# Vision transformer layer with patch tokenizer, spiking attention and routed expert feed-forward

A Trainium2 kernel in raw Bass, and a series of changes to it. Each change is traced through the code, then its result is given.

The kernel keeps one layer of 592 tokens (`TOK`) in on-chip memory as five tiles of up to 128 tokens, and gives each engine its own block of instructions, ordered against the other blocks by counted semaphores. In the expert part the tensor engine runs `first`, `second` and `turn_back` for the eight experts, with PSUM banks 0 to 3 for the hidden layer, 4 and 5 for the sum, and 6 and 7 for the transposed result. The scalar engine applies `relu` and `statistics`, the vector engine runs `close_sum` and `finish`, which writes `z`, and the pool engine stages weights with `prepare` and sums `z` into `acc` with `add`. Two scalar copies first fill `acc` from banks 6 and 7; the first raises `acc_ok` and the second raises `z_ok`, so both counts run one ahead of the adds and the finishes. The vector engine makes the last additions tile by tile, and each one releases an output DMA through `out_ok`.

## The inputs

The reference program's inputs, by name, type and shape:

~~~text
x: float32 [16, 96, 96, 3]
cls_tok: float32 [1, 1, 128]
L0_tok_conv_w: float32 [16, 16, 15, 128]
L0_tok_conv_b: float32 [128]
L0_tok_gamma: float32 [128]
L0_tok_beta: float32 [128]
L0_tok_dense_w: float32 [128, 128]
L0_tok_dense_b: float32 [128]
L0_attn_Wqkv: float32 [384, 128]
L0_attn_gamma: float32 [384]
L0_attn_beta: float32 [384]
L0_attn_Wproj: float32 [128, 128]
L0_attn_bproj: float32 [128]
L0_ffn_router_w: float32 [128, 8]
L0_ffn_w1: float32 [8, 128, 512]
L0_ffn_b1: float32 [8, 512]
L0_ffn_w2: float32 [8, 512, 128]
L0_ffn_b2: float32 [8, 128]
L0_ffn_gamma: float32 [8, 128]
L0_ffn_beta: float32 [8, 128]
~~~

## The kernel

This version passes the check below. Parts that the changes do not touch are left out, as marked.

~~~python
from contextlib import ExitStack
import numpy as np
import concourse.bass as bass
from concourse import mybir
F32 = mybir.dt.float32
BF16 = mybir.dt.bfloat16
ALU = mybir.AluOpType
ACT = mybir.ActivationFunctionType
AX = mybir.AxisListType
B, IMG, CH, PATCH, D = 16, 96, 3, 16, 128
SIDE = IMG // PATCH
NP = SIDE * SIDE
NT = NP + 1
TOK = B * NT
PTOK = B * NP
TILES = -(-TOK // 128)
PAD = TILES * 128
HEADS, HD = 8, 16
E, F = 8, 512
FT = F // 128
BANK = 512
CUTS = ((0, BANK), (BANK, TOK))
PCUTS = ((0, BANK), (BANK, PTOK))
XROW = (IMG + 2) * CH
RNE = float(2 ** 23)
TIE = float(2 ** -22)
CAP = 4.0
V_B1, V_B2, V_CONVB, V_TG, V_TB, V_DENSEB, V_AG, V_AB, V_BPROJ, V_CLS, NV = 0, 32, 40, 41, 42, 43, 44, 47, 50, 51, 52
C_ID, C_CENTRE, C_NOT_LAST, C_NOT_FIRST, C_EVEN, C_ODD, C_RANK, C_TOP, C_BOTTOM, C_EPS, C_KEEP, CN = \
    0, 128, 256, 257, 258, 259, 260, 268, 269, 270, 273, 275
EPS = (1e-3, 1e-5, 1e-6)
# ... lines 32 to 47 left out
class Steps:
    def __init__(self, eng, sem):
        self.eng, self.sem, self.n = eng, sem, 0
    def mark(self, ins):
        self.n += 1
        ins.then_inc(self.sem, 1)
    def wait(self):
        self.eng.wait_ge(self.sem, self.n)
    def then(self, ins):
        self.mark(ins)
        self.wait()
def vit_layer(nc, consts, x, cls_tok, conv_w, conv_b, tok_g, tok_b, dense_w, dense_b, wqkv, attn_g, attn_b,
              wproj, bproj, router_w, w1, b1, w2, b2, ffn_g, ffn_b, out):
    with ExitStack() as ctx:
        def sb(name, shape, dt=F32):
            return ctx.enter_context(nc.sbuf_tensor(name, shape, dt))
        def sem(name):
            return ctx.enter_context(nc.semaphore(name))
# ... lines 66 to 78 left out
        XT = sb("XT", [128, 8, PTOK])
# ... lines 80 to 98 left out
        H = sb("H", [128, B, NT])
# ... lines 100 to 103 left out
        wpart = sb("wpart", [128, 3, 5, D], BF16)
        spk = sb("spk", [128, TOK])
        spk2 = sb("spk2", [128, TOK])
        xs = sb("xs", [128, TOK], BF16)
        bnst = sb("bnst", [128, 3, 2, 6])
        bnmv = sb("bnmv", [128, 3, 2])
# ... lines 110 to 113 left out
        wsh_room = wsh[:, :, :, :].rearrange("p s m n -> p (s m n)")
        pre = xt_room[:, 0:3 * TOK].rearrange("p (k n) -> p k n", k=3)
        pre2 = wsh_room[:, 0:3 * TOK].rearrange("p (k n) -> p k n", k=3)
        qe = sb("qe", [128, 2, TOK], BF16)
        kvs = sb("kvs", [128, 2, PAD], BF16)
        vtok = sb("vtok", [128, B // 2, D], BF16)
        A = sb("A", [128, 4, B // 2, 2 * NT], BF16)
        av0 = sb("av0", [128, 4, 4, NT])
        av = sb("av", [128, B, NT])
        av2 = sb("av2", [128, TOK])
        os_ = sb("os", [128, TOK], BF16)
        X3 = sb("X3", [128, PAD])
        rw = sb("rw", [128, E])
        L = sb("L", [128, TILES, E])
        g = [sb(f"g{i}", [128, TILES, E]) for i in range(7)]
        gs = sb("gs", [128, 6, TILES])
        W8 = sb("W8", [128, TILES, E])
        wT = sb("wT", [E, PAD])
        fb = sb("fb", [E, D])
        gbc = sb("gbc", [128, E, D])
        w1r = sb("w1r", [128, E, F])
        w2r = sb("w2r", [128, E, FT, D])
        w2m = sb("w2m", [128, E, FT])
        w1s = sb("w1s", [128, 2, F])
        w2s = sb("w2s", [128, 2, FT, D])
        hs = xt_room[:, 3 * TOK:3 * TOK + FT * TOK].rearrange("p (f n) -> p f n", f=FT)
        ysum = sb("ysum", [128, PAD])
        junk = sb("junk", [128, TILES, 128], BF16)
        b1s = sb("b1s", [128, 2, FT])
        ssq = sb("ssq", [128, TILES])
        f_s = sb("f_s", [128, 6, TILES])
        frw = sb("frw", [128, TILES])
        z = sb("z", [128, TILES, D])
        acc = sb("acc", [128, TILES, D])
        PS = ctx.enter_context(nc.psum_tensor("PS", [128, 8, BANK], F32))
        def wide(bank, cols):
            return PS[:, bank:bank + 2, :].rearrange("p b n -> p (b n)")[:, 0:cols]
        def tile5(bank, t, rows=128):
            return PS[0:rows, bank + t // 4, (t % 4) * 128:(t % 4) * 128 + 128]
        s_cst, s_x, s_vec = sem("s_cst"), [sem("s_x0"), sem("s_x1")], sem("s_vec")
        s_halo_rows = sem("s_halo_rows")
        s_w = [sem(f"s_shift{i}") for i in range(5)]
        s_whalo, s_wt, s_dw, s_rw, s_w1, s_w2, s_gb = (sem(n) for n in
                                                      ("s_whalo", "s_wt", "s_dw", "s_rw", "s_w1", "s_w2", "s_gb"))
        pads = sem("pads")
        wpads = sem("wpads")
        tails = sem("tails")
        halo_ok = sem("halo_ok")
        px_act, px_dve = sem("px_act"), sem("px_dve")
        xt_ps, xt_act, xt_dve = sem("xt_ps"), sem("xt_act"), sem("xt_dve")
        small_ps, small_sb = sem("small_ps"), sem("small_sb")
        wk_ok, conv_ps, y_ok, sq_ok = sem("wk_ok"), sem("conv_ps"), sem("y_ok"), sem("sq_ok")
        dense_ok = sem("dense_ok")
        var_ps, v_ok, root_ok, diag_ok, bc_ps = sem("var_ps"), sem("v_ok"), sem("root_ok"), sem("diag_ok"), sem("bc_ps")
        t_ps, t_sb = sem("t_ps"), sem("t_sb")
        h0_ok, h_ok = sem("h0_ok"), sem("h_ok")
        wparts_ok, xs_ok = sem("wparts_ok"), sem("xs_ok")
        qkv_ps, bn_var, bn_root, bn_ok, pre_ok, spike_ok = (sem(n) for n in
                                                            ("qkv_ps", "bn_var", "bn_root", "bn_ok", "pre_ok", "spike_ok"))
        vt_ps, vt_sb, sc_ps, sc_sb, av_ps, os_ok = (sem(n) for n in
                                                    ("vt_ps", "vt_sb", "sc_ps", "sc_sb", "av_ps", "os_ok"))
        proj_ps, h2_ok, x3_ok = sem("proj_ps"), sem("h2_ok"), sem("x3_ok")
        h2t_ps, lg_ps, lg_sb, gap, gexp, gate_ok, wT_ps, wT_sb = (sem(n) for n in (
            "h2t_ps", "lg_ps", "lg_sb", "gap", "gexp", "gate_ok", "wT_ps", "wT_sb"))
        w2m_ok, w1_slot, w2_slot, b1_slot, out_ok, z_last = sem("w2m_ok"), sem("b1_slot"), sem("z_last"), sem("w1_slot"), sem("w2_slot"), sem("out_ok")
        g_ps, relu_ok, mm2_done, ysum_ok, turn_ps, ssq_ok, froot, z_ok, acc_ok, fch, ffac = (sem(n) for n in (
            "g_ps", "relu_ok", "mm2_done", "ysum_ok", "turn_ps", "ssq_ok", "froot", "z_ok", "acc_ok", "fch", "ffac"))
        beta_ps, beta_sb, s_out = sem("beta_ps"), sem("beta_sb"), sem("s_out")
        dve_own, pool_own, act_own = sem("dve_own"), sem("pool_own"), sem("act_own")
        def gather(copy, k):
            m, c = k // 3, k % 3
            pix = xin[:, 1 + 8 * m:9 + 8 * m, CH:CH + IMG * CH].rearrange("p r (j w c) -> p j r w c", w=PATCH, c=CH)
            return copy(own_px[:, k, :, :].rearrange("p j (r w) -> p j r w", w=PATCH), pix[:, :, :, :, c])
        block = ctx.enter_context(nc.Block())
        @block.sync
        def _(sp):
            nc.sync.dma_start(cst[:, :], consts).then_inc(s_cst, 16)
            bands = x.rearrange("b (i r) w c -> (b i) r (w c)", r=PATCH)
            sp.wait_ge(pads, 3)
            for m in range(2):
                nc.sync.dma_start(xin[:, 1 + 8 * m:9 + 8 * m, CH:CH + IMG * CH],
                                  bands[:, 8 * m:8 * m + 8, :]).then_inc(s_x[m], 16)
            nc.sync.dma_start(xin[1:96, 0, CH:CH + IMG * CH], bands[0:95, PATCH - 1, :]).then_inc(s_halo_rows, 16)
            nc.sync.dma_start(xin[0:95, PATCH + 1, CH:CH + IMG * CH], bands[1:96, 0, :]).then_inc(s_halo_rows, 16)
            wq = conv_w.rearrange("i j c d -> (i j) (c d)")
            sp.wait_ge(wpads, 4)
            for s, step in ((0, 0), (1, 1), (2, -1), (3, PATCH), (4, -PATCH)):
                cols = slice(3 * s * D, (3 * s + 3) * D)
                if step == 0:
                    nc.sync.dma_start(wsh[:, 0, :, :], wq[:, cols].rearrange("(m q) n -> q m n", m=2)).then_inc(s_w[s], 16)
                    continue
                for m in range(2):
                    lo, hi = max(0, 128 * m + step), min(256, 128 * m + 128 + step)
                    nc.sync.dma_start(wsh[lo - step - 128 * m:hi - step - 128 * m, s, m, :],
                                      wq[lo:hi, cols]).then_inc(s_w[s], 16)
            nc.sync.dma_start(wt[:, 0:3, :], wqkv.rearrange("(k p) c -> p k c", p=128)).then_inc(s_wt, 16)
            nc.sync.dma_start(wt[:, 3, :], wproj).then_inc(s_wt, 16)
            nc.sync.dma_start(dw[:, :], dense_w).then_inc(s_dw, 16)
            nc.sync.dma_start(rw[:, :], router_w).then_inc(s_rw, 16)
            nc.sync.dma_start(w2r[:, :, :, :], w2.rearrange("e (f p) d -> p e f d", p=128)).then_inc(s_w2, 16)
            nc.sync.dma_start(w1r[:, :, :], w1.rearrange("e p f -> p e f")).then_inc(s_w1, 16)
            nc.sync.dma_start(gbc[:, :, :].rearrange("p e d -> p (e d)"),
                              ffn_g.rearrange("e d -> (e d)").partition_broadcast(128)).then_inc(s_gb, 16)
            nc.sync.dma_start(fb[:, :], ffn_b).then_inc(s_gb, 16)
            rows = out.rearrange("b n d -> (b n) d")
            for t in range(TILES):
                sp.wait_ge(out_ok, t + 1)
                n = min(128, TOK - 128 * t)
                nc.sync.dma_start(rows[128 * t:128 * t + n, :], acc[0:n, t, :]).then_inc(s_out, 16)
            sp.wait_ge(s_out, 16 * TILES)
        @block.gpsimd
        def _(pool):
# ... lines 226 to 243 left out
            xw = xin[:, :, :].rearrange("p r (w c) -> p r w c", c=CH)
            pool.wait_ge(wpads, 4)
            pool.wait_ge(s_cst, 16)
            pool.wait_ge(s_x[0], 16)
            pool.wait_ge(s_x[1], 16)
            for side, col in ((0, 0), (1, PATCH + 1)):
                for c in range(CH):
# ... lines 251 to 253 left out
                    ).then_inc(halo_ok, 1)
            pool.wait_ge(s_halo_rows, 32)
            for side, row, mask in ((2, 0, C_TOP), (3, PATCH + 1, C_BOTTOM)):
                for c in range(CH):
                    nc.gpsimd.tensor_scalar(
                        halo[:, :, c, side, :],
                        xw[:, row, 1:IMG + 1, c].rearrange("p (j w) -> p j w", w=PATCH),
                        cst[0:96, mask:mask + 1], None, ALU.mult).then_inc(halo_ok, 1)
            pool.wait_ge(small_sb, 2)
            pool.wait_ge(tails, 8)
            nc.gpsimd.tensor_scalar(H[:, :, 0], sq[:, 0:B], 0.0, vecT[:, V_CLS:V_CLS + 1], ALU.mult, ALU.add).then_inc(h_ok, 1)
            nc.gpsimd.tensor_scalar(Hc[:, :, 0], sq[:, 0:B], 0.0, vecC[:, V_CLS:V_CLS + 1], ALU.mult, ALU.add).then_inc(h_ok, 1)
            def prepare(e, slot):
                nc.gpsimd.tensor_copy(w1s[:, slot, :], w1r[:, bass.ds(e, 1), :].rearrange("p o f -> p (o f)")).then_inc(w1_slot, 1)
                nc.gpsimd.tensor_tensor(w2s[:, slot, :, :], w2r[:, bass.ds(e, 1), :, :].rearrange("p o f d -> p (o f) d"),
                                        w2m[:, bass.ds(e, 1), :].rearrange("p o f -> p (o f)").unsqueeze(2).to_broadcast([128, FT, D]),
                                        ALU.subtract).then_inc(w2_slot, 1)
                nc.gpsimd.tensor_copy(b1s[:, slot, :], vecT[:, bass.ds(e * FT + V_B1, FT)]).then_inc(b1_slot, 1)
            def add(e):
                pool.wait_ge(z_ok, e + 2)
                nc.gpsimd.tensor_tensor(acc[:, :, :], acc[:, :, :], z[:, :, :], ALU.add).then_inc(acc_ok, 1)
            pool.wait_ge(s_w1, 16)
            pool.wait_ge(w2m_ok, 1)
            prepare(0, 0)
            prepare(1, 1)
            pool.wait_ge(z_ok, 1)
            with pool.Fori(0, E // 2 - 1) as i:
                for slot in range(2):
                    pool.wait_ge(mm2_done, i * (2 * FT) + (slot + 1) * FT)
                    prepare(i * 2 + (slot + 2), slot)
                    pool.wait_ge(acc_ok, i * 2 + (slot + 1))
                    add(i * 2 + slot)
            pool.wait_ge(acc_ok, E - 1)
            add(E - 2)
        @block.tensor
        def _(pe):
            pe.wait_ge(s_cst, 16)
            pe.wait_ge(s_vec, 160)
            nc.tensor.transpose(PS[:, 4, 0:NV], vec[0:NV, :], ident[0:NV, 0:NV]).then_inc(small_ps, 1)
            def turn(k, half):
                n = 2 * k + half
                if n >= 4:
                    pe.wait_ge(xt_act if half == 0 else xt_dve, n // 2 - 1)
                for j in range(3):
                    pj = 3 * half + j
# ... lines 299 to 306 left out
            for k in range(6):
                pe.wait_ge(px_act if k % 3 == 0 else px_dve, 1 + k // 3 if k % 3 == 0 else k - k // 3)
                for half in range(2):
                    turn(k, half)
            pe.wait_ge(small_sb, 1)
            nc.tensor.matmul(PS[:, 4, 128:128 + NV], centre, vecT[:, :], start=True, stop=True).then_inc(small_ps, 1)
            pe.wait_ge(halo_ok, 12)
            for k in (6, 7):
                for half in range(2):
                    turn(k, half)
            for k in range(8):
                if k == 2:
                    pe.wait_ge(s_wt, 32)
                    for v in range(4):
                        mm = nc.tensor.transpose(PS[:, 5, 128 * v:128 * v + 128], wt[:, v, :], ident)
                    mm.then_inc(small_ps, 1)
                    pe.wait_ge(s_dw, 16)
                    pe.wait_ge(small_sb, 2)
                    nc.tensor.matmul(PS[:, 4, 200:201], dw[:, :], vecT[:, V_TB:V_TB + 1], start=True, stop=True).then_inc(small_ps, 1)
                    pe.wait_ge(small_sb, 4)
                    nc.tensor.matmul(PS[:, 4, 202:203], centre, c0[:, 0:1], start=True, stop=True).then_inc(small_ps, 1)
                pe.wait_ge(wk_ok, k + 1)
                pe.wait_ge(xt_act, k + 1)
                pe.wait_ge(xt_dve, k + 1)
                rows = 128 if k < 7 else 64
                for n, (a, b) in enumerate(PCUTS):
                    mm = nc.tensor.matmul(PS[:, 6 + n, 0:b - a], wkc[0:rows, k, :], XT[0:rows, k, a:b],
                                          start=(k == 0), stop=(k == 7))
            mm.then_inc(conv_ps, 1)
            def squares(n, bank):
                pe.wait_ge(sq_ok, n)
                for t in range(TILES):
                    mm = nc.tensor.matmul(PS[:, bank, t:t + 1], sq[:, 128 * t:128 * t + 128], ones[:, :], start=True, stop=True)
                mm.then_inc(var_ps, 1)
            def spread(n, bank):
                pe.wait_ge(diag_ok, n)
                for t in range(TILES):
                    mm = nc.tensor.matmul(tile5(bank, t), twos[:, :], diag[:, t, :], start=True, stop=True)
                mm.then_inc(bc_ps, 1)
            pe.wait_ge(y_ok, 1)
            pe.wait_ge(dense_ok, 2)
            for v in range(2):
                for n, (a, b) in enumerate(PCUTS):
                    mm = nc.tensor.matmul(PS[:, 2 * v + n, 0:b - a], dwg[:, v, :], ysb[:, a:b], start=True, stop=True)
                mm.then_inc(t_ps, 1)
            squares(1, 6)
            pe.wait_ge(small_sb, 5)
            spread(1, 4)
            squares(2, 6)
# ... lines 356 to 364 left out
            def scores(rnd, banks):
                for p in range(4):
                    pr = 4 * rnd + p
                    for half in range(2):
                        col = NT * (2 * pr + half)
                        for hp in range(4):
                            mm = nc.tensor.matmul(
                                PS[64 * half:64 * half + 64, banks[hp], 2 * NT * p:2 * NT * p + 2 * NT],
                                kvs[32 * hp:32 * hp + 32, 0, col:col + 64], qe[32 * hp:32 * hp + 32, :, col:col + NT],
                                start=True, stop=True)
                mm.then_inc(sc_ps, 1)
            pe.wait_ge(spike_ok, 3)
# ... lines 377 to 388 left out
            for rnd in range(2):
                pe.wait_ge(sc_sb, rnd + 1)
                for p in range(4):
                    pr = 4 * rnd + p
                    for half in range(2):
                        rows = slice(64 * half, 64 * half + NT)
                        for hp in range(4):
                            mm = nc.tensor.matmul(
                                PS[32 * hp:32 * hp + 32, 2 * rnd + half, 2 * NT * p:2 * NT * p + 2 * NT],
                                vtok[rows, pr, 32 * hp:32 * hp + 32], A[rows, hp, pr, :], start=True, stop=True)
                mm.then_inc(av_ps, 1)
            pe.wait_ge(os_ok, 1)
# ... lines 401 to 409 left out
            for t in range(TILES):
                n = min(128, TOK - 128 * t)
                mm = nc.tensor.transpose(tile5(6, t, n), H[:, :, :].rearrange("p b n -> p (b n)")[:, 128 * t:128 * t + n], ident)
            mm.then_inc(h2t_ps, 1)
            pe.wait_ge(x3_ok, 1)
            pe.wait_ge(s_rw, 16)
            for t in range(TILES):
                mm = nc.tensor.matmul(PS[:, 0, 16 + E * t:16 + E * t + E], X3[:, 128 * t:128 * t + 128], rw[:, :], start=True, stop=True)
            mm.then_inc(lg_ps, 1)
            pe.wait_ge(lg_sb, 1)
            pe.wait_ge(bc_ps, 3)
            def first(slot, f):
                for n, (a, b) in enumerate(CUTS):
                    mm = nc.tensor.matmul(PS[:, 2 * (f % 2) + n, 0:b - a], w1s[:, slot, 128 * f:128 * f + 128], X3[:, a:b],
                                          start=True, stop=True)
                mm.then_inc(g_ps, 1)
            def second(slot, f):
                for n, (a, b) in enumerate(CUTS):
                    mm = nc.tensor.matmul(PS[:, 4 + n, 0:b - a], w2s[:, slot, f, :], hs[:, f, a:b],
                                          start=(f == 0), stop=(f == FT - 1))
                mm.then_inc(mm2_done, 1)
            def turn_back():
                for t in range(TILES):
                    mm = nc.tensor.transpose(tile5(6, t), ysum[:, 128 * t:128 * t + 128], ident)
                mm.then_inc(turn_ps, 1)
            def window(e, slot, begin=False, end=False):
                for f in range(FT):
                    pe.wait_ge(relu_ok, e * FT + (f + 1))
                    if f < 2:
                        first(slot, f + 2)
                    elif not end:
                        if f == 2:
                            pe.wait_ge(w1_slot, e + 2)
                        first(1 - slot, f - 2)
                    if f == 0:
                        pe.wait_ge(w2_slot, e + 1)
                        if not begin:
                            pe.wait_ge(ysum_ok, e)
                    second(slot, f)
                    if f == 1 and not begin:
                        pe.wait_ge(z_ok, e)
                        turn_back()
            pe.wait_ge(w1_slot, 1)
            first(0, 0)
            first(0, 1)
            window(0, 0, begin=True)
            with pe.Fori(0, E // 2 - 1) as i:
                window(i * 2 + 1, 1)
                window(i * 2 + 2, 0)
            window(E - 1, 1, end=True)
            pe.wait_ge(gate_ok, 1)
            for t in range(TILES):
                mm = nc.tensor.transpose(tile5(0, t, E), W8[:, t, :], ident)
            mm.then_inc(wT_ps, 1)
            pe.wait_ge(ysum_ok, E)
            pe.wait_ge(z_ok, E)
            turn_back()
            pe.wait_ge(s_gb, 32)
            pe.wait_ge(wT_sb, 1)
            for t in range(TILES):
                mm = nc.tensor.matmul(tile5(2, t), wT[:, 128 * t:128 * t + 128], fb[:, :], start=True, stop=True)
            mm.then_inc(beta_ps, 1)
        @block.scalar
        def _(act):
            for m in range(2):
                act.wait_ge(s_x[m], 16)
                gather(nc.scalar.copy, 3 * m).then_inc(px_act, 1)
            act.wait_ge(small_ps, 1)
            nc.scalar.copy(vecT[:, :], PS[:, 4, 0:NV]).then_inc(small_sb, 1)
            def evacuate(k):
                rows = 128 if k < 7 else 64
                act.wait_ge(xt_ps, 2 * k + 1)
                nc.scalar.copy(
                    XT[0:rows, k, :].rearrange("p (q j) -> p j q", j=SIDE)[:, 0:3, :],
                    PS[0:rows, 2 * k % 4, 0:288].rearrange("p (j q) -> p j q", j=3)).then_inc(xt_act, 1)
            for k in range(6):
                evacuate(k)
            act.wait_ge(small_ps, 2)
            nc.scalar.copy(vecC[:, :], PS[:, 4, 128:128 + NV]).then_inc(small_sb, 1)
            evacuate(6)
            evacuate(7)
            act.wait_ge(small_ps, 3)
            nc.scalar.copy(wtT[:, 0:4, :], PS[:, 5, :].rearrange("p (k c) -> p k c", k=4)).then_inc(small_sb, 1)
            act.wait_ge(small_ps, 4)
            nc.scalar.activation(c0[:, 0:1], PS[:, 4, 200:201], ACT.Identity,
                                 bias=vecT[:, V_DENSEB:V_DENSEB + 1]).then_inc(small_sb, 1)
            act.wait_ge(small_ps, 5)
            nc.scalar.copy(c0[:, 1:2], PS[:, 4, 202:203]).then_inc(small_sb, 1)
            act.wait_ge(conv_ps, 1)
            nc.scalar.activation(ysb[:, :], wide(6, PTOK), ACT.Identity, bias=vecC[:, V_CONVB:V_CONVB + 1]).then_inc(y_ok, 1)
            act.wait_ge(tails, 8)
            act.wait_ge(h_ok, 2)
            nc.scalar.activation(sq[:, 0:PTOK], wide(6, PTOK), ACT.Square, bias=vecC[:, V_CONVB:V_CONVB + 1]).then_inc(sq_ok, 1)
            def root(n):
                act.wait_ge(v_ok, n)
                nc.scalar.activation(r_s[:, :], r_v[:, :], ACT.Sqrt).then_inc(root_ok, 1)
            act.wait_ge(t_ps, 1)
            nc.scalar.copy(h0[:, 0, :], wide(0, PTOK)).then_inc(t_sb, 1)
            root(1)
            act.wait_ge(t_ps, 2)
            nc.scalar.copy(h0[:, 1, :], wide(2, PTOK)).then_inc(t_sb, 1)
            act.wait_ge(h0_ok, 1)
            nc.scalar.activation(Hc[:, :, 1:NT], h1[:, :].rearrange("p (b n) -> p b n", b=B), ACT.Identity,
                                 bias=c0[:, 1:2]).then_inc(h_ok, 1)
            act.wait_ge(h_ok, 3)
            nc.scalar.activation(sq[:, 0:TOK], Hc[:, :, :].rearrange("p b n -> p (b n)"), ACT.Square).then_inc(sq_ok, 1)
            root(2)
            act.wait_ge(h0_ok, 2)
            nc.scalar.activation(H[:, :, 1:NT], ysb[:, :].rearrange("p (b n) -> p b n", b=B), ACT.Identity,
                                 bias=c0[:, 0:1]).then_inc(h_ok, 1)
            act.wait_ge(bn_var, 1)
            nc.scalar.activation(bn_s[:, 0, :], bnmv[:, :, 1], ACT.Sqrt, bias=cst[:, C_EPS + 1:C_EPS + 2]).then_inc(bn_root, 1)
            act.wait_ge(bn_ok, 1)
            for which, bank in ((1, 0), (0, 2), (2, 6)):
                nc.scalar.activation(pre[:, which, :], wide(bank, TOK), ACT.Relu, scale=bn_scale[:, which:which + 1],
                                     bias=bn_shift[:, which:which + 1]).then_inc(pre_ok, 1)
            act.wait_ge(vt_ps, 1)
            nc.scalar.copy(vtok[:, :, :].rearrange("p r d -> p (r d)"), PS[:, 5, :].bitcast(BF16)).then_inc(vt_sb, 1)
            act.wait_ge(h2_ok, 1)
            nc.scalar.activation(sq[:, 0:TOK], Hc[:, :, :].rearrange("p b n -> p (b n)"), ACT.Square).then_inc(sq_ok, 1)
            root(3)
            act.wait_ge(h2t_ps, 1)
            nc.scalar.copy(acc[:, 0:4, :], PS[:, 6, :].rearrange("p (t d) -> p t d", d=D)).then_inc(acc_ok, 1)
            nc.scalar.copy(acc[0:TOK - 512, 4, :], PS[0:TOK - 512, 7, 0:D]).then_inc(z_ok, 1)
            act.wait_ge(gap, 1)
            nc.scalar.activation(gs[:, 3, :], gs[:, 2, :], ACT.Exp).then_inc(gexp, 1)
            act.wait_ge(gexp, 1)
            nc.scalar.activation(junk[:, 0, 0:1], cst[:, C_EPS:C_EPS + 1], ACT.Sqrt).then_inc(act_own, 1)
            def relu(e, slot, f, begin=False):
                act.wait_ge(g_ps, e * FT + (f + 1))
                if not begin:
                    act.wait_ge(mm2_done, e * FT + (f + 1 - FT))
                if f == 0:
                    act.wait_ge(b1_slot, e + 1)
                nc.scalar.activation(hs[:, f, :], wide(2 * (f % 2), TOK), ACT.Relu, bias=b1s[:, slot, f:f + 1]).then_inc(relu_ok, 1)
            def statistics(e):
                act.wait_ge(turn_ps, e + 1)
                for t in range(TILES):
                    nc.scalar.activation(junk[:, t, :], tile5(6, t), ACT.Square,
                                         accum_out=ssq[:, t:t + 1]).then_inc(ssq_ok, 1)
                act.wait_ge(ssq_ok, e * TILES + TILES)
                nc.scalar.activation(f_s[:, 0, :], ssq[:, :], ACT.Sqrt, scale=1.0 / D,
                                     bias=cst[:, C_EPS + 2:C_EPS + 3]).then_inc(froot, 1)
            def window(e, slot, begin=False, end=False):
                relu(e, slot, 2, begin)
                relu(e, slot, 3, begin)
                if not begin:
                    statistics(e - 1)
                if not end:
                    relu(e + 1, 1 - slot, 0)
                    relu(e + 1, 1 - slot, 1)
            relu(0, 0, 0, begin=True)
            relu(0, 0, 1, begin=True)
            window(0, 0, begin=True)
            with act.Fori(0, E // 2 - 1) as i:
                window(i * 2 + 1, 1)
                window(i * 2 + 2, 0)
            window(E - 1, 1, end=True)
            act.wait_ge(wT_ps, 1)
            nc.scalar.copy(wT[:, :], wide(0, PAD)[0:E, :]).then_inc(wT_sb, 1)
            statistics(E - 1)
        @block.vector
        def _(dve):
            own = Steps(dve, dve_own)
            for tile_, val in ((ones[:, :], 1.0), (twos[:, :], 2.0), (sq[:, :], 1.0), (kvs[:, :, TOK:PAD], 0.0),
                               (X3[:, TOK:PAD], 0.0), (ysum[:, TOK:PAD], 0.0), (acc[:, TILES - 1, :], 0.0)):
                nc.vector.memset(tile_, val).then_inc(tails, 1)
            dve.wait_ge(s_cst, 16)
# ... lines 578 to 582 left out
            def evacuate(k):
                rows = 128 if k < 7 else 64
                dve.wait_ge(xt_ps, 2 * k + 2)
                nc.vector.tensor_copy(
                    XT[0:rows, k, :].rearrange("p (q j) -> p j q", j=SIDE)[:, 3:6, :],
                    PS[0:rows, (2 * k + 1) % 4, 0:288].rearrange("p (j q) -> p j q", j=3)).then_inc(xt_dve, 1)
# ... lines 589 to 615 left out
            dve.wait_ge(s_dw, 16)
            dve.wait_ge(small_sb, 1)
            own.then(nc.vector.tensor_scalar(dwg[:, 0, :], dw[:, :], vecT[:, V_TG:V_TG + 1], None, ALU.mult))
            own.then(nc.vector.tensor_reduce(mean8[:, 0:1], dwg[:, 0, :], AX.X, ALU.add))
            own.then(nc.vector.tensor_scalar(nmean8[:, 0:1], mean8[:, 0:1], 1.0 / D, None, ALU.mult))
            nc.vector.tensor_scalar(dwg[:, 1, :], dwg[:, 0, :], nmean8[:, 0:1], None, ALU.subtract).then_inc(dense_ok, 2)
            dve.wait_ge(small_sb, 3)
            own.then(nc.vector.tensor_reduce(mean8[:, 1:2], wtT[:, 3, :], AX.X, ALU.add))
            own.then(nc.vector.tensor_scalar(nmean8[:, 1:2], mean8[:, 1:2], 1.0 / D, None, ALU.mult))
# ... lines 625 to 633 left out
            own.then(nc.vector.tensor_reduce(w2m[:, :, :], w2r[:, :, :, :], AX.X, ALU.add))
            nc.vector.tensor_scalar(w2m[:, :, :], w2m[:, :, :], 1.0 / D, None, ALU.mult).then_inc(w2m_ok, 1)
            def factor(n, bank):
                dve.wait_ge(var_ps, n)
                nc.vector.tensor_scalar(r_v[:, :], PS[:, bank, 0:TILES], 1.0 / D, EPS[n - 1], ALU.mult, ALU.add).then_inc(v_ok, 1)
                dve.wait_ge(root_ok, n)
                own.then(nc.vector.reciprocal(r_a[:, :], r_s[:, :]))
                own.then(nc.vector.tensor_tensor(r_b[:, :], r_v[:, :], r_a[:, :], ALU.mult))
                own.then(nc.vector.tensor_tensor(r_c[:, :], r_b[:, :], r_s[:, :], ALU.add))
                own.then(nc.vector.reciprocal(r_h[:, :], r_c[:, :]))
                nc.vector.tensor_tensor(diag[:, :, :], ident.unsqueeze(1).to_broadcast([128, TILES, 128]),
                                        r_h[:, :].unsqueeze(2).to_broadcast([128, TILES, 128]), ALU.mult).then_inc(diag_ok, 1)
# ... lines 646 to 711 left out
            dve.wait_ge(bc_ps, 3)
            nc.vector.tensor_tensor(X3[:, 0:TOK], wide(2, TOK), flat_c, ALU.mult).then_inc(x3_ok, 1)
            def bc(col):
                return col.unsqueeze(2).to_broadcast([128, TILES, E])
            dve.wait_ge(lg_ps, 1)
            nc.vector.tensor_copy(L[:, :, :], PS[:, 0, 16:16 + TILES * E].rearrange("p (t e) -> p t e", e=E)).then_inc(lg_sb, 1)
            dve.wait_ge(lg_sb, 1)
            rank = cst[:, C_RANK:C_RANK + E].unsqueeze(1).to_broadcast([128, TILES, E])
            def best(level, values, top, pick):
                own.then(nc.vector.tensor_reduce(top, values, AX.X, ALU.max))
                own.then(nc.vector.tensor_tensor(g[0][:, :, :], values, bc(top), ALU.is_equal))
                own.then(nc.vector.tensor_tensor(g[1][:, :, :], g[0][:, :, :], rank, ALU.mult))
                own.then(nc.vector.tensor_reduce(gs[:, 5, :], g[1][:, :, :], AX.X, ALU.max))
                own.then(nc.vector.tensor_tensor(pick, g[1][:, :, :], bc(gs[:, 5, :]), ALU.is_equal))
            best(0, L[:, :, :], gs[:, 0, :], g[2][:, :, :])
            own.then(nc.vector.scalar_tensor_tensor(g[3][:, :, :], g[2][:, :, :], -3.0e38, L[:, :, :], ALU.mult, ALU.add))
            best(1, g[3][:, :, :], gs[:, 1, :], g[4][:, :, :])
            nc.vector.tensor_tensor(gs[:, 2, :], gs[:, 1, :], gs[:, 0, :], ALU.subtract).then_inc(gap, 1)
            dve.wait_ge(gexp, 1)
            own.then(nc.vector.tensor_scalar(gs[:, 4, :], gs[:, 3, :], 1.0, None, ALU.add))
            own.then(nc.vector.reciprocal(gs[:, 5, :], gs[:, 4, :]))
            own.then(nc.vector.tensor_tensor(gs[:, 4, :], gs[:, 3, :], gs[:, 5, :], ALU.mult))
            own.then(nc.vector.tensor_tensor(g[5][:, :, :], g[2][:, :, :], bc(gs[:, 5, :]), ALU.mult))
            own.then(nc.vector.tensor_tensor(g[6][:, :, :], g[4][:, :, :], bc(gs[:, 4, :]), ALU.mult))
            nc.vector.tensor_tensor(W8[:, :, :], g[5][:, :, :], g[6][:, :, :], ALU.add).then_inc(gate_ok, 1)
            dve.wait_ge(gate_ok, 1)
            def close_sum(e, slot, begin=False):
                dve.wait_ge(mm2_done, e * FT + FT)
                if not begin:
                    dve.wait_ge(turn_ps, e)
                bias = vecC[:, V_B2 + e:V_B2 + e + 1] if isinstance(e, int) else vecC[:, bass.ds(e + V_B2, 1)]
                nc.vector.scalar_tensor_tensor(ysum[:, 0:TOK], wide(4, TOK), bias, X3[:, 0:TOK], ALU.add,
                                               ALU.add).then_inc(ysum_ok, 1)
            def finish(e, last=False):
                dve.wait_ge(ssq_ok, e * TILES + TILES)
                nc.vector.tensor_scalar(f_s[:, 1, :], ssq[:, :], 1.0 / D, EPS[2], ALU.mult, ALU.add).then_inc(fch, 1)
                dve.wait_ge(froot, e + 1)
                nc.vector.reciprocal(f_s[:, 2, :], f_s[:, 0, :]).then_inc(fch, 1)
                dve.wait_ge(fch, e * 5 + 2)
                nc.vector.tensor_tensor(f_s[:, 3, :], f_s[:, 1, :], f_s[:, 2, :], ALU.mult).then_inc(fch, 1)
                dve.wait_ge(fch, e * 5 + 3)
                nc.vector.tensor_tensor(f_s[:, 4, :], f_s[:, 3, :], f_s[:, 0, :], ALU.add).then_inc(fch, 1)
                dve.wait_ge(fch, e * 5 + 4)
                nc.vector.reciprocal(f_s[:, 5, :], f_s[:, 4, :]).then_inc(fch, 1)
                dve.wait_ge(fch, e * 5 + 5)
                gate = W8[:, :, e:e + 1] if isinstance(e, int) else W8[:, :, bass.ds(e, 1)]
                nc.vector.scalar_tensor_tensor(frw[:, :], f_s[:, 5, :], 2.0, gate.rearrange("p t o -> p (t o)"), ALU.mult,
                                               ALU.mult).then_inc(ffac, 1)
                dve.wait_ge(ffac, e + 1)
                dve.wait_ge(acc_ok, e + 1)
                gamma = gbc[:, e, :] if isinstance(e, int) else gbc[:, bass.ds(e, 1), :].rearrange("p o d -> p (o d)")
                for t in range(TILES):
                    zt = nc.vector.scalar_tensor_tensor(z[:, t, :], tile5(6, t), frw[:, t:t + 1], gamma, ALU.mult, ALU.mult)
                    if last:
                        zt.then_inc(z_last, 1)
                if not last:
                    zt.then_inc(z_ok, 1)
            def window(e, slot, begin=False):
                if not begin:
                    finish(e - 1)
                close_sum(e, slot, begin)
            dve.wait_ge(s_gb, 32)
            window(0, 0, begin=True)
            with dve.Fori(0, E // 2 - 1) as i:
                window(i * 2 + 1, 1)
                window(i * 2 + 2, 0)
            window(E - 1, 1)
            dve.wait_ge(beta_ps, 1)
            dve.wait_ge(acc_ok, E)
            nc.vector.tensor_tensor(acc[:, :, :].rearrange("p t d -> p (t d)"), wide(2, PAD),
                                    acc[:, :, :].rearrange("p t d -> p (t d)"), ALU.add).then_inc(beta_sb, 1)
            finish(E - 1, last=True)
            dve.wait_ge(beta_sb, 1)
            for t in range(TILES):
                dve.wait_ge(z_last, t + 1)
                nc.vector.tensor_tensor(acc[:, t, :], acc[:, t, :], z[:, t, :], ALU.add).then_inc(out_ok, 1)
_INS = ['x', 'cls_tok', 'L0_tok_conv_w', 'L0_tok_conv_b', 'L0_tok_gamma', 'L0_tok_beta', 'L0_tok_dense_w',
        'L0_tok_dense_b', 'L0_attn_Wqkv', 'L0_attn_gamma', 'L0_attn_beta', 'L0_attn_Wproj', 'L0_attn_bproj',
        'L0_ffn_router_w', 'L0_ffn_w1', 'L0_ffn_b1', 'L0_ffn_w2', 'L0_ffn_b2', 'L0_ffn_gamma', 'L0_ffn_beta']
def kernel(**inputs):
    import concourse.bacc as _bacc
    from concourse.bass_utils import run_bass_kernel_spmd as _run
    nc = _bacc.Bacc("TRN2", target_bir_lowering=False, num_devices=1)
    arrays = {"consts_dram": constants()}
    for name in _INS:
        arrays[f"in_{name}_dram"] = np.ascontiguousarray(inputs[name])
    args = [nc.dram_tensor(n, a.shape, F32, kind="ExternalInput").ap() for n, a in arrays.items()]
    out = nc.dram_tensor("out_dram", (B, NT, D), F32, kind="ExternalOutput").ap()
    vit_layer(nc, *args, out)
    r = _run(nc, [arrays], core_ids=[0])
    return r.results[0]["out_dram"]
~~~

## The check

Each version is built for the chip and then run in the instruction-level simulator with its race detector on. The run must end, and the outputs must be finite and agree with the reference within bounds. A version can fail by a data race (a PSUM bank conflict among them), a semaphore race, a deadlock, NaN or inf, wrong values, a read of memory that it has not written, or a refusal by the build. The simulator fills memory that was never written with NaN and refuses most reads of bytes that still belong to an earlier tile.

## Change 1, to the kernel above

~~~diff
--- before.py
+++ after.py
@@ -173,9 +173,9 @@
         vt_ps, vt_sb, sc_ps, sc_sb, av_ps, os_ok = (sem(n) for n in
                                                     ("vt_ps", "vt_sb", "sc_ps", "sc_sb", "av_ps", "os_ok"))
         proj_ps, h2_ok, x3_ok = sem("proj_ps"), sem("h2_ok"), sem("x3_ok")
-        h2t_ps, lg_ps, lg_sb, gap, gexp, gate_ok, wT_ps, wT_sb = (sem(n) for n in (
-            "h2t_ps", "lg_ps", "lg_sb", "gap", "gexp", "gate_ok", "wT_ps", "wT_sb"))
-        w2m_ok, w1_slot, w2_slot, b1_slot, out_ok, z_last = sem("w2m_ok"), sem("b1_slot"), sem("z_last"), sem("w1_slot"), sem("w2_slot"), sem("out_ok")
+        h2t_ps, h2t_sb, lg_ps, lg_sb, gap, gexp, gate_ok, wT_ps, wT_sb = (sem(n) for n in (
+            "h2t_ps", "h2t_sb", "lg_ps", "lg_sb", "gap", "gexp", "gate_ok", "wT_ps", "wT_sb"))
+        w2m_ok, w1_slot, w2_slot, b1_slot, out_ok = sem("w2m_ok"), sem("b1_slot"), sem("w1_slot"), sem("w2_slot"), sem("out_ok")
         g_ps, relu_ok, mm2_done, ysum_ok, turn_ps, ssq_ok, froot, z_ok, acc_ok, fch, ffac = (sem(n) for n in (
             "g_ps", "relu_ok", "mm2_done", "ysum_ok", "turn_ps", "ssq_ok", "froot", "z_ok", "acc_ok", "fch", "ffac"))
         beta_ps, beta_sb, s_out = sem("beta_ps"), sem("beta_sb"), sem("s_out")
@@ -270,20 +270,21 @@
                                         ALU.subtract).then_inc(w2_slot, 1)
                 nc.gpsimd.tensor_copy(b1s[:, slot, :], vecT[:, bass.ds(e * FT + V_B1, FT)]).then_inc(b1_slot, 1)
             def add(e):
-                pool.wait_ge(z_ok, e + 2)
+                pool.wait_ge(z_ok, e * TILES + TILES)
                 nc.gpsimd.tensor_tensor(acc[:, :, :], acc[:, :, :], z[:, :, :], ALU.add).then_inc(acc_ok, 1)
             pool.wait_ge(s_w1, 16)
             pool.wait_ge(w2m_ok, 1)
             prepare(0, 0)
             prepare(1, 1)
-            pool.wait_ge(z_ok, 1)
+            pool.wait_ge(h2t_sb, 1)
+            pool.wait_ge(act_own, 1)
             with pool.Fori(0, E // 2 - 1) as i:
                 for slot in range(2):
                     pool.wait_ge(mm2_done, i * (2 * FT) + (slot + 1) * FT)
                     prepare(i * 2 + (slot + 2), slot)
-                    pool.wait_ge(acc_ok, i * 2 + (slot + 1))
+                    pool.wait_ge(acc_ok, i * 2 + slot)
                     add(i * 2 + slot)
-            pool.wait_ge(acc_ok, E - 1)
+            pool.wait_ge(acc_ok, E - 2)
             add(E - 2)
         @block.tensor
         def _(pe):
@@ -321,7 +322,7 @@
                         mm = nc.tensor.transpose(PS[:, 5, 128 * v:128 * v + 128], wt[:, v, :], ident)
                     mm.then_inc(small_ps, 1)
                     pe.wait_ge(s_dw, 16)
-                    pe.wait_ge(small_sb, 2)
+                    pe.wait_ge(small_sb, 1)
                     nc.tensor.matmul(PS[:, 4, 200:201], dw[:, :], vecT[:, V_TB:V_TB + 1], start=True, stop=True).then_inc(small_ps, 1)
                     pe.wait_ge(small_sb, 4)
                     nc.tensor.matmul(PS[:, 4, 202:203], centre, c0[:, 0:1], start=True, stop=True).then_inc(small_ps, 1)
@@ -447,11 +448,12 @@
                             pe.wait_ge(ysum_ok, e)
                     second(slot, f)
                     if f == 1 and not begin:
-                        pe.wait_ge(z_ok, e)
+                        pe.wait_ge(z_ok, (e - 1) * TILES)
                         turn_back()
             pe.wait_ge(w1_slot, 1)
             first(0, 0)
             first(0, 1)
+            pe.wait_ge(h2t_sb, 1)
             window(0, 0, begin=True)
             with pe.Fori(0, E // 2 - 1) as i:
                 window(i * 2 + 1, 1)
@@ -462,7 +464,7 @@
                 mm = nc.tensor.transpose(tile5(0, t, E), W8[:, t, :], ident)
             mm.then_inc(wT_ps, 1)
             pe.wait_ge(ysum_ok, E)
-            pe.wait_ge(z_ok, E)
+            pe.wait_ge(z_ok, TILES * (E - 1))
             turn_back()
             pe.wait_ge(s_gb, 32)
             pe.wait_ge(wT_sb, 1)
@@ -529,8 +531,8 @@
             nc.scalar.activation(sq[:, 0:TOK], Hc[:, :, :].rearrange("p b n -> p (b n)"), ACT.Square).then_inc(sq_ok, 1)
             root(3)
             act.wait_ge(h2t_ps, 1)
-            nc.scalar.copy(acc[:, 0:4, :], PS[:, 6, :].rearrange("p (t d) -> p t d", d=D)).then_inc(acc_ok, 1)
-            nc.scalar.copy(acc[0:TOK - 512, 4, :], PS[0:TOK - 512, 7, 0:D]).then_inc(z_ok, 1)
+            nc.scalar.copy(acc[:, 0:4, :], PS[:, 6, :].rearrange("p (t d) -> p t d", d=D)).then_inc(act_own, 1)
+            nc.scalar.copy(acc[0:TOK - 512, 4, :], PS[0:TOK - 512, 7, 0:D]).then_inc(h2t_sb, 1)
             act.wait_ge(gap, 1)
             nc.scalar.activation(gs[:, 3, :], gs[:, 2, :], ACT.Exp).then_inc(gexp, 1)
             act.wait_ge(gexp, 1)
@@ -758,14 +760,12 @@
                 nc.vector.scalar_tensor_tensor(frw[:, :], f_s[:, 5, :], 2.0, gate.rearrange("p t o -> p (t o)"), ALU.mult,
                                                ALU.mult).then_inc(ffac, 1)
                 dve.wait_ge(ffac, e + 1)
-                dve.wait_ge(acc_ok, e + 1)
+                if not (isinstance(e, int) and e == 0):
+                    dve.wait_ge(acc_ok, e)
                 gamma = gbc[:, e, :] if isinstance(e, int) else gbc[:, bass.ds(e, 1), :].rearrange("p o d -> p (o d)")
                 for t in range(TILES):
-                    zt = nc.vector.scalar_tensor_tensor(z[:, t, :], tile5(6, t), frw[:, t:t + 1], gamma, ALU.mult, ALU.mult)
-                    if last:
-                        zt.then_inc(z_last, 1)
-                if not last:
-                    zt.then_inc(z_ok, 1)
+                    nc.vector.scalar_tensor_tensor(z[:, t, :], tile5(6, t), frw[:, t:t + 1], gamma, ALU.mult,
+                                                   ALU.mult).then_inc(z_ok, 1)
             def window(e, slot, begin=False):
                 if not begin:
                     finish(e - 1)
@@ -777,13 +777,13 @@
                 window(i * 2 + 2, 0)
             window(E - 1, 1)
             dve.wait_ge(beta_ps, 1)
-            dve.wait_ge(acc_ok, E)
+            dve.wait_ge(acc_ok, E - 1)
             nc.vector.tensor_tensor(acc[:, :, :].rearrange("p t d -> p (t d)"), wide(2, PAD),
                                     acc[:, :, :].rearrange("p t d -> p (t d)"), ALU.add).then_inc(beta_sb, 1)
-            finish(E - 1, last=True)
+            finish(E - 1)
             dve.wait_ge(beta_sb, 1)
             for t in range(TILES):
-                dve.wait_ge(z_last, t + 1)
+                dve.wait_ge(z_ok, TILES * (E - 1) + t + 1)
                 nc.vector.tensor_tensor(acc[:, t, :], acc[:, t, :], z[:, t, :], ALU.add).then_inc(out_ok, 1)
 _INS = ['x', 'cls_tok', 'L0_tok_conv_w', 'L0_tok_conv_b', 'L0_tok_gamma', 'L0_tok_beta', 'L0_tok_dense_w',
         'L0_tok_dense_b', 'L0_attn_Wqkv', 'L0_attn_gamma', 'L0_attn_beta', 'L0_attn_Wproj', 'L0_attn_bproj',
~~~

The change moves the scalar copies into `acc` onto `act_own` and `h2t_sb`, recounts `z_ok` and `acc_ok`, and lowers one tensor-engine `small_sb` wait from 2 to 1. Two things are to be checked: whether each `add` follows the writes to `acc` and `z` it needs, and whether the matmul into `PS[:, 4, 200:201]` is kept apart from the scalar engine's read of bank 4 into `vecC`.

`acc_ok` is now raised by adds alone and `z_ok` five times per `finish`. Before its loop the pool engine waits for `act_own` and `h2t_sb`, which the two copies into `acc` raise. `add(e)` then waits for `acc_ok` at e, which means adds 0 to e - 1, and for `z_ok` at 5e + 5, which means every tile of `finish(e)`. This place holds.

`small_sb` reaches 1 with the copy into `vecT` and 2 with the copy into `vecC`, which reads columns 128 to 179 of bank 4. On the scalar engine the second copy follows `evacuate(5)`. The matmul into `PS[:, 4, 200:201]` now stands behind `pe.wait_ge(small_sb, 1)`, which the `vecT` copy alone meets. In `turn(7, 0)`, n is 14 and the wait asks for `xt_act` at 6, which is `evacuate(5)`, one instruction short of the `vecC` copy.

The tensor engine can therefore write bank 4 while the scalar engine reads it. The Trainium skill, "PSUM — Partial Sum Buffer", states that two engines in one bank and quadrant collide even at disjoint columns. That is a data race.

Verdict: it fails with a data race.

Result: the version failed with a data race.

~~~text
PsumBankConflict: PSUM bank conflict (core 0): PE WRITE(PS) and the earlier Activation READ(PS) both use PSUM bank 4, partitions 0-31, and nothing orders them: the earlier instruction is Activation instruction #10 and engine PE is only synchronized with Activation instructions through #9. Two engines may not access one 2048-byte PSUM bank within the same 32-partition quadrant at the same time, reads included and whether or not their bytes overlap (here partitions 0-127 on Activation and 0-127 on PE): the bank is one single-ported RAM per partition and the hardware does not arbitrate. On trn2 the NEFF runs to completion and NRT reports TRAINIUM_NC_ERROR_TYPE_PSUM_COLLISION (NRT_EXEC_COMPLETED_WITH_ERR, code 1004), a colliding read can return corrupted data and a colliding Activation or DVE write is mostly dropped; measured for every pairing of a PE write, an Activation read or write and a DVE read or write in one block, clean across quadrants and across banks. Order the two with a semaphore wait, or put them on different banks. (neuron-cc's scheduler fences such pairs, in a pass concourse does not run; Tile serializes the accesses to each PSUM bank.)
[cut]
~~~

## Change 2, to the kernel above

~~~diff
--- before.py
+++ after.py
@@ -281,9 +281,9 @@
                 for slot in range(2):
                     pool.wait_ge(mm2_done, i * (2 * FT) + (slot + 1) * FT)
                     prepare(i * 2 + (slot + 2), slot)
-                    pool.wait_ge(acc_ok, i * 2 + (slot + 1))
+                    pool.wait_ge(acc_ok, i * 2 + slot)
                     add(i * 2 + slot)
-            pool.wait_ge(acc_ok, E - 1)
+            pool.wait_ge(acc_ok, E - 2)
             add(E - 2)
         @block.tensor
         def _(pe):
~~~

The change lowers by one the `acc_ok` thresholds for which the pool engine waits before each `add`. Two things are to be checked: whether each `add` starts only after the previous `add` has finished writing `acc`, and whether the first `add` starts only after both scalar copies into `acc` have landed.

`acc_ok` is raised once by the scalar copy into `acc[:, 0:4, :]` and once per `add`. `z_ok` is raised once by the copy into `acc[0:TOK - 512, 4, :]` and once by each of `finish(0)` to `finish(6)`. `add(e)` still begins with `pool.wait_ge(z_ok, e + 2)`, and e + 2 increments cannot arrive without the one from `finish(e)`. The writes of `z` in `finish(e)` stand behind `dve.wait_ge(acc_ok, e + 1)`. Before `add(e)` only e adds exist, so e + 1 needs all of them and the copy. The wait on `z_ok` thus carries the end of `add(e - 1)`, although `acc_ok` is asked for only e.

For `add(0)` the threshold on `acc_ok` is 0 and the one on `z_ok` is 2. `finish(1)` needs `acc_ok` at 2, which includes `add(0)` itself, so the two increments are those of the second copy and of `finish(0)`. `finish(0)` waited for `acc_ok` at 1, which at that point only the first copy can give. Both copies have landed before the first add.

Verdict: it passes the check.

Result: the version passed the check.

## Change 3, on top of change 2

~~~diff
--- before.py
+++ after.py
@@ -173,9 +173,9 @@
         vt_ps, vt_sb, sc_ps, sc_sb, av_ps, os_ok = (sem(n) for n in
                                                     ("vt_ps", "vt_sb", "sc_ps", "sc_sb", "av_ps", "os_ok"))
         proj_ps, h2_ok, x3_ok = sem("proj_ps"), sem("h2_ok"), sem("x3_ok")
-        h2t_ps, lg_ps, lg_sb, gap, gexp, gate_ok, wT_ps, wT_sb = (sem(n) for n in (
-            "h2t_ps", "lg_ps", "lg_sb", "gap", "gexp", "gate_ok", "wT_ps", "wT_sb"))
-        w2m_ok, w1_slot, w2_slot, b1_slot, out_ok, z_last = sem("w2m_ok"), sem("b1_slot"), sem("z_last"), sem("w1_slot"), sem("w2_slot"), sem("out_ok")
+        h2t_ps, h2t_sb, lg_ps, lg_sb, gap, gexp, gate_ok, wT_ps, wT_sb = (sem(n) for n in (
+            "h2t_ps", "h2t_sb", "lg_ps", "lg_sb", "gap", "gexp", "gate_ok", "wT_ps", "wT_sb"))
+        w2m_ok, w1_slot, w2_slot, b1_slot, out_ok = sem("w2m_ok"), sem("b1_slot"), sem("w1_slot"), sem("w2_slot"), sem("out_ok")
         g_ps, relu_ok, mm2_done, ysum_ok, turn_ps, ssq_ok, froot, z_ok, acc_ok, fch, ffac = (sem(n) for n in (
             "g_ps", "relu_ok", "mm2_done", "ysum_ok", "turn_ps", "ssq_ok", "froot", "z_ok", "acc_ok", "fch", "ffac"))
         beta_ps, beta_sb, s_out = sem("beta_ps"), sem("beta_sb"), sem("s_out")
@@ -270,7 +270,7 @@
                                         ALU.subtract).then_inc(w2_slot, 1)
                 nc.gpsimd.tensor_copy(b1s[:, slot, :], vecT[:, bass.ds(e * FT + V_B1, FT)]).then_inc(b1_slot, 1)
             def add(e):
-                pool.wait_ge(z_ok, e + 2)
+                pool.wait_ge(z_ok, e * TILES + TILES)
                 nc.gpsimd.tensor_tensor(acc[:, :, :], acc[:, :, :], z[:, :, :], ALU.add).then_inc(acc_ok, 1)
             pool.wait_ge(s_w1, 16)
             pool.wait_ge(w2m_ok, 1)
@@ -447,7 +447,7 @@
                             pe.wait_ge(ysum_ok, e)
                     second(slot, f)
                     if f == 1 and not begin:
-                        pe.wait_ge(z_ok, e)
+                        pe.wait_ge(z_ok, (e - 1) * TILES)
                         turn_back()
             pe.wait_ge(w1_slot, 1)
             first(0, 0)
@@ -462,7 +462,7 @@
                 mm = nc.tensor.transpose(tile5(0, t, E), W8[:, t, :], ident)
             mm.then_inc(wT_ps, 1)
             pe.wait_ge(ysum_ok, E)
-            pe.wait_ge(z_ok, E)
+            pe.wait_ge(z_ok, TILES * (E - 1))
             turn_back()
             pe.wait_ge(s_gb, 32)
             pe.wait_ge(wT_sb, 1)
@@ -529,8 +529,8 @@
             nc.scalar.activation(sq[:, 0:TOK], Hc[:, :, :].rearrange("p b n -> p (b n)"), ACT.Square).then_inc(sq_ok, 1)
             root(3)
             act.wait_ge(h2t_ps, 1)
-            nc.scalar.copy(acc[:, 0:4, :], PS[:, 6, :].rearrange("p (t d) -> p t d", d=D)).then_inc(acc_ok, 1)
-            nc.scalar.copy(acc[0:TOK - 512, 4, :], PS[0:TOK - 512, 7, 0:D]).then_inc(z_ok, 1)
+            nc.scalar.copy(acc[:, 0:4, :], PS[:, 6, :].rearrange("p (t d) -> p t d", d=D)).then_inc(act_own, 1)
+            nc.scalar.copy(acc[0:TOK - 512, 4, :], PS[0:TOK - 512, 7, 0:D]).then_inc(h2t_sb, 1)
             act.wait_ge(gap, 1)
             nc.scalar.activation(gs[:, 3, :], gs[:, 2, :], ACT.Exp).then_inc(gexp, 1)
             act.wait_ge(gexp, 1)
@@ -758,14 +758,12 @@
                 nc.vector.scalar_tensor_tensor(frw[:, :], f_s[:, 5, :], 2.0, gate.rearrange("p t o -> p (t o)"), ALU.mult,
                                                ALU.mult).then_inc(ffac, 1)
                 dve.wait_ge(ffac, e + 1)
-                dve.wait_ge(acc_ok, e + 1)
+                if not (isinstance(e, int) and e == 0):
+                    dve.wait_ge(acc_ok, e)
                 gamma = gbc[:, e, :] if isinstance(e, int) else gbc[:, bass.ds(e, 1), :].rearrange("p o d -> p (o d)")
                 for t in range(TILES):
-                    zt = nc.vector.scalar_tensor_tensor(z[:, t, :], tile5(6, t), frw[:, t:t + 1], gamma, ALU.mult, ALU.mult)
-                    if last:
-                        zt.then_inc(z_last, 1)
-                if not last:
-                    zt.then_inc(z_ok, 1)
+                    nc.vector.scalar_tensor_tensor(z[:, t, :], tile5(6, t), frw[:, t:t + 1], gamma, ALU.mult,
+                                                   ALU.mult).then_inc(z_ok, 1)
             def window(e, slot, begin=False):
                 if not begin:
                     finish(e - 1)
@@ -777,13 +775,13 @@
                 window(i * 2 + 2, 0)
             window(E - 1, 1)
             dve.wait_ge(beta_ps, 1)
-            dve.wait_ge(acc_ok, E)
+            dve.wait_ge(acc_ok, E - 1)
             nc.vector.tensor_tensor(acc[:, :, :].rearrange("p t d -> p (t d)"), wide(2, PAD),
                                     acc[:, :, :].rearrange("p t d -> p (t d)"), ALU.add).then_inc(beta_sb, 1)
-            finish(E - 1, last=True)
+            finish(E - 1)
             dve.wait_ge(beta_sb, 1)
             for t in range(TILES):
-                dve.wait_ge(z_last, t + 1)
+                dve.wait_ge(z_ok, TILES * (E - 1) + t + 1)
                 nc.vector.tensor_tensor(acc[:, t, :], acc[:, t, :], z[:, t, :], ALU.add).then_inc(out_ok, 1)
 _INS = ['x', 'cls_tok', 'L0_tok_conv_w', 'L0_tok_conv_b', 'L0_tok_gamma', 'L0_tok_beta', 'L0_tok_dense_w',
         'L0_tok_dense_b', 'L0_attn_Wqkv', 'L0_attn_gamma', 'L0_attn_beta', 'L0_attn_Wproj', 'L0_attn_bproj',
~~~

The change drops `z_last`, counts `z_ok` per tile and `acc_ok` from the adds alone, and lets the scalar copies into `acc` raise `act_own` and `h2t_sb`. Two things are to be checked: whether the first `turn_back` writes banks 6 and 7 only after those copies have read them, and whether `add(0)` starts only after both copies have written `acc`.

The first `turn_back` is called in the tensor engine's `window` for e = 1 at f = 1, where the wait on `z_ok` asks for 0. The same pass has already waited for `relu_ok` at 1 · 4 + 2 = 6. Those increments come from `relu` calls that stand after both copies in the scalar block. The Trainium skill, "TensorE: Matmul & The Clock Gate", calls the scalar engine strict FIFO, so six finished calls put both reads of banks 6 and 7 behind them. A later `turn_back` in window e waits for 5(e - 1), every tile of `finish(e - 2)`.

`add(0)` waits for `z_ok` at 5. `finish(0)` starts once `ssq_ok` is 5, raised by `statistics(0)`, also behind the copies in that FIFO, so both copies have written `acc`.

The pool engine's `pool.wait_ge(z_ok, 1)` now needs the first tile of `finish(0)`. The path to it asks for `w1_slot`, `w2_slot` and `b1_slot` at no more than 2, which `prepare(0, 0)` and `prepare(1, 1)` give ahead of that wait. No circle forms, and `finish(e)` reuses `z` only at `acc_ok` e.

Verdict: it passes the check.

Result: the version passed the check.

## Change 4, on top of change 3

~~~diff
--- before.py
+++ after.py
@@ -276,7 +276,8 @@
             pool.wait_ge(w2m_ok, 1)
             prepare(0, 0)
             prepare(1, 1)
-            pool.wait_ge(z_ok, 1)
+            pool.wait_ge(h2t_sb, 1)
+            pool.wait_ge(act_own, 1)
             with pool.Fori(0, E // 2 - 1) as i:
                 for slot in range(2):
                     pool.wait_ge(mm2_done, i * (2 * FT) + (slot + 1) * FT)
@@ -452,6 +453,7 @@
             pe.wait_ge(w1_slot, 1)
             first(0, 0)
             first(0, 1)
+            pe.wait_ge(h2t_sb, 1)
             window(0, 0, begin=True)
             with pe.Fori(0, E // 2 - 1) as i:
                 window(i * 2 + 1, 1)
~~~

The change replaces the pool engine's first `z_ok` wait with waits for `h2t_sb` and `act_own`, and adds a tensor-engine wait for `h2t_sb` before the first `window`. Two things are to be checked: whether `h2t_sb` can reach 1 without work that lies behind the new waits, and whether the pool engine's `act_own` wait implies that the copy into `acc[:, 0:4, :]` has finished.

The copy that raises `h2t_sb` waits for `h2t_ps`, which the tensor engine raises well ahead of its new wait. The instruction before the copies on the scalar engine is in `root(3)`. The tensor engine has itself passed `pe.wait_ge(bc_ps, 3)`; `spread` gives that count after `diag_ok` 3, and `factor` raises `diag_ok` only after `root_ok` 3. So `root(3)` is done, and only the met wait on `h2t_ps` stands before the copies. `w1_slot` at 1 comes from `prepare(0, 0)`, ahead of the pool engine's waits. `window(0, 0, begin=True)`, the `prepare` calls in the loop and the adds all lie behind the new waits, and the copies use none of them.

`act_own` is raised in the scalar block by the copy into `acc[:, 0:4, :]` and, later, by the one-column `ACT.Sqrt` that follows `act.wait_ge(gexp, 1)`. The Trainium skill, "PSUM — Partial Sum Buffer", states that ScalarE's queue is strict FIFO, so a count of 1 stands for the copy. `h2t_sb` belongs to the next copy in that queue. With both met, `acc` is filled before `add(0)`.

Verdict: it passes the check.

Result: the version passed the check.

## Change 5, on top of change 3

~~~diff
--- before.py
+++ after.py
@@ -138,7 +138,7 @@
         w2s = sb("w2s", [128, 2, FT, D])
         hs = xt_room[:, 3 * TOK:3 * TOK + FT * TOK].rearrange("p (f n) -> p f n", f=FT)
         ysum = sb("ysum", [128, PAD])
-        junk = sb("junk", [128, TILES, 128], BF16)
+        junk = sb("junk", [128, 2, 128])
         b1s = sb("b1s", [128, 2, FT])
         ssq = sb("ssq", [128, TILES])
         f_s = sb("f_s", [128, 6, TILES])
@@ -276,7 +276,8 @@
             pool.wait_ge(w2m_ok, 1)
             prepare(0, 0)
             prepare(1, 1)
-            pool.wait_ge(z_ok, 1)
+            pool.wait_ge(h2t_sb, 1)
+            pool.wait_ge(act_own, 1)
             with pool.Fori(0, E // 2 - 1) as i:
                 for slot in range(2):
                     pool.wait_ge(mm2_done, i * (2 * FT) + (slot + 1) * FT)
@@ -452,6 +453,7 @@
             pe.wait_ge(w1_slot, 1)
             first(0, 0)
             first(0, 1)
+            pe.wait_ge(h2t_sb, 1)
             window(0, 0, begin=True)
             with pe.Fori(0, E // 2 - 1) as i:
                 window(i * 2 + 1, 1)
@@ -545,7 +547,7 @@
             def statistics(e):
                 act.wait_ge(turn_ps, e + 1)
                 for t in range(TILES):
-                    nc.scalar.activation(junk[:, t, :], tile5(6, t), ACT.Square,
+                    nc.scalar.activation(junk[:, t % 2, :], tile5(6, t), ACT.Square,
                                          accum_out=ssq[:, t:t + 1]).then_inc(ssq_ok, 1)
                 act.wait_ge(ssq_ok, e * TILES + TILES)
                 nc.scalar.activation(f_s[:, 0, :], ssq[:, :], ACT.Sqrt, scale=1.0 / D,
~~~

The change makes `junk` a two-slot F32 buffer that `statistics` indexes with `t % 2`, and makes the pool and tensor engines wait for `h2t_sb`, the pool also for `act_own`. Two things are to be checked: whether writes to one `junk` slot by successive activations are ordered, and whether the new waits put both scalar copies into `acc` before `add(0)`.

`statistics` issues five activations, t = 0 to 4, and each writes all 128 columns of `junk[:, t % 2, :]`. Tiles 0, 2 and 4 share slot 0, and tiles 1 and 3 share slot 1. The wait `act.wait_ge(turn_ps, e + 1)` stands once, ahead of the loop. Each activation raises `ssq_ok`, but `act.wait_ge(ssq_ok, e * TILES + TILES)` comes only after the fifth has been issued. Between the write of slot 0 at t = 0 and the one at t = 2, the scalar engine waits for nothing.

In the version it starts from, each t had its own slot of `junk`, and the `ssq_ok` wait separated one call from the next. Here the second write of a slot is issued with no completion of the first observed, a data race in the first `statistics(0)`. The race is on scratch: the sums go to separate columns of `ssq`, and no printed line reads `junk`.

The other waits are in order. The copy into `acc[:, 0:4, :]` raises `act_own`, the next copy raises `h2t_sb`, and the pool engine waits for both before `add(0)`.

Verdict: it fails with a data race.

Result: the version failed with a data race.

~~~text
RaceCondition: Single-core race (core 0)
WRITE(junk) without proper synchronization with prior op WRITE(junk) which is Activation instruction #44, but this WRITE is only synchronized with Activation instructions through #41.
Prior Instruction I-870 : ACT Activation wait:S[turn_ps]>=R[Activation_tmp_853] out=[dt.float32@junk_set:[[256, 128], [1, 128]], dt.float32@ssq_set:[[5, 128], [1, 1]]] in=[dt.float32@PS_set+3072:[[4096, 128], [1, 128]], 0, 1, 0] func=ActivationFunctionType.Square  update:S[ssq_ok]++1
Current Instruction I-872 : ACT Activation out=[dt.float32@junk_set:[[256, 128], [1, 128]], dt.float32@ssq_set+2:[[5, 128], [1, 1]]] in=[dt.float32@PS_set+3328:[[4096, 128], [1, 128]], 0, 1, 0] func=ActivationFunctionType.Square  update:S[ssq_ok]++1
~~~

## Change 6, on top of change 3

~~~diff
--- before.py
+++ after.py
@@ -276,7 +276,8 @@
             pool.wait_ge(w2m_ok, 1)
             prepare(0, 0)
             prepare(1, 1)
-            pool.wait_ge(z_ok, 1)
+            pool.wait_ge(h2t_sb, 1)
+            pool.wait_ge(act_own, 1)
             with pool.Fori(0, E // 2 - 1) as i:
                 for slot in range(2):
                     pool.wait_ge(mm2_done, i * (2 * FT) + (slot + 1) * FT)
~~~

The change replaces the pool engine's `z_ok` wait ahead of its loop with waits for `h2t_sb` and `act_own`. Two things are to be checked: whether the tensor engine's first `turn_back` writes banks 6 and 7 only after the scalar copies into `acc` have read them, and whether the pool engine's two waits are satisfied by those copies before `add(0)` runs.

The first `turn_back` belongs to the tensor engine's `window` for e = 1 at f = 1. Its own wait, `pe.wait_ge(z_ok, (e - 1) * TILES)`, asks for 0, but the head of that pass is `pe.wait_ge(relu_ok, e * FT + (f + 1))`, which asks for 6. The six `relu` activations come after both copies into `acc` in the scalar block, and also after `act.wait_ge(gexp, 1)`. ScalarE's queue is strict FIFO, so their completion covers the copies' reads of banks 6 and 7.

The copy into `acc[:, 0:4, :]` raises `act_own`, and the copy into `acc[0:TOK - 512, 4, :]` raises `h2t_sb`. The only later `act_own` increment in that block, from the one-column `ACT.Sqrt`, follows both. The pool engine needs 1 of each, so both copies have landed when its loop starts.

Both waits stand after `prepare(0, 0)` and `prepare(1, 1)`, so the tensor engine has its `w1_slot` 1, and the copies wait for `h2t_ps`, which it raises ahead of its `w1_slot` wait. `add(0)` further waits for `z_ok` at 5, all tiles of `finish(0)`, and `add(e)` for `acc_ok` at e, which counts adds 0 to e - 1.

Verdict: it passes the check.

Result: the version passed the check.
